# A change to a kernel

A Trainium2 kernel in raw Bass. Each change is traced through the code before it is run; then its result is given, and at the end why.

## The inputs

From the reference program:

~~~python
kernel_name = 'mk_seq_postln_d1_jaxref_r8_6c5482'
~~~

The reference program's inputs, by name, type and shape:

~~~text
L0_attn_x: float32 [32, 256, 128]
L0_attn_W_attn: float32 [384, 128]
L0_attn_W_proj: float32 [128, 128]
L0_attn_lora_attn_A: float32 [128, 64]
L0_attn_lora_attn_B: float32 [64, 384]
L0_attn_lora_proj_A: float32 [128, 64]
L0_attn_lora_proj_B: float32 [64, 128]
L0_attn_bn_gamma: float32 [384]
L0_attn_bn_beta: float32 [384]
L0_ffn_router_ln_scale: float32 [128]
L0_ffn_router_ln_bias: float32 [128]
L0_ffn_router_w: float32 [8, 128]
L0_ffn_router_b: float32 [8]
L0_ffn_expert_ln_scale: float32 [8, 128]
L0_ffn_expert_ln_bias: float32 [8, 128]
L0_ffn_w1: float32 [8, 512, 128]
L0_ffn_b1: float32 [8, 512]
L0_ffn_w2: float32 [8, 128, 512]
L0_ffn_b2: float32 [8, 128]
~~~

## The kernel

This version passes the check below. Parts that the changes do not touch are left out, as marked.

~~~python
from contextlib import ExitStack
import concourse.bass as bass
from concourse import mybir
F32 = mybir.dt.float32
BF16 = mybir.dt.bfloat16
F16 = mybir.dt.float16
I32 = mybir.dt.int32
U32 = mybir.dt.uint32
ALU = mybir.AluOpType
ACT = mybir.ActivationFunctionType
AXX = mybir.AxisListType.X
P = 128
MASKED = -1e30
EPS_BN = 1e-5
EPS_POST = 1e-5
EPS_FFN = 1e-6
RSQRT_GUESS = float(0x5F3759DF)
RSQRT_OPS = 14
class Progress:
    def __init__(self, eng, sem):
        self.eng, self.sem, self.base, self.n = eng, sem, 0, 0
    def did(self, ins):
        ins.then_inc(self.sem, 1)
        self.n += 1
    def settle(self):
        self.eng.wait_ge(self.sem, self.base + self.n)
def wait(eng, sem, value):
    if isinstance(value, int) and value <= 0:
        return
    eng.wait_ge(sem, value)
def run_steps(eng, step, total, unroll, front, back, progress=None, per_step=0):
    loops = (total - front - back) // unroll
    for k in range(front):
        step(k, k % unroll, k // unroll, k)
    if loops:
        start = progress.n if progress else 0
        with eng.Fori(0, loops) as i:
            if progress:
                progress.base = eng.snap(i * (unroll * per_step))
            for j in range(front, front + unroll):
                step(eng.snap(i * unroll + j), j % unroll, eng.snap(i + j // unroll), None)
            if progress:
                assert progress.n - start == unroll * per_step, (progress.n - start, unroll * per_step)
        if progress:
            progress.base, progress.n = 0, start + loops * unroll * per_step
    for k in range(front + loops * unroll, total):
        step(k, k % unroll, k // unroll, k)
def build(nc, x, w_attn, w_proj, la_a, la_b, lp_a, lp_b, gamma, beta, r_ls, r_lb, r_w, r_b,
          e_ls, e_lb, w1, b1, w2, b2, out):
    NB, T, C = x.shape
    E, H, _ = w1.shape
    R = la_a.shape[1]
    HC = H // P
    NTOK = NB * T
    NT = NTOK // P
    TPB = T // P
    CAP = NTOK + P
    DUMMY = E * CAP
    NTILE = 2 * NT + E - 1 + 1
    NTILE += NTILE % 2
    assert C == P and TPB == 2
    queue = nc.dram_tensor("queue", [DUMMY + E * P, P], F32, kind="Internal").ap()
    yrows = nc.dram_tensor("yrows", [NTILE * P, P], F32, kind="Internal").ap()
    with ExitStack() as ctx:
        def sb(name, shape, dt=F32):
            return ctx.enter_context(nc.sbuf_tensor(name, shape, dt))
        def sem(name):
            return ctx.enter_context(nc.semaphore(name))
        bank = [ctx.enter_context(nc.psum_tensor(f"bank{i}", [P, 512], F32)) for i in range(8)]
# ... lines 70 to 74 left out
        oh_all = sb("oh_all", [P, NT, 2, E])
        pos_all = sb("pos_all", [P, NT, 2], I32)
# ... lines 77 to 79 left out
        def late(shape):
            n, at = 1, late_used[0]
            for d in shape[1:]:
                n *= d
            late_used[0] += n
            assert late_used[0] <= NTOK
            names = "abcd"[:len(shape) - 1]
            return xT[:, at:at + n].rearrange(f"p ({' '.join(names)}) -> p {' '.join(names)}",
                                              **dict(zip(names, shape[1:])))
        ident = sb("ident", [P, P])
        ident_b = sb("ident_b", [P, P], BF16)
        mask_b = sb("mask_b", [P, P], BF16)
        before = sb("before", [P, P], F16)
# ... lines 93 to 98 left out
        iota_e = sb("iota_e", [P, E])
        part = sb("part", [P, 1])
        one_col = sb("one_col", [P, 1])
        s_const, s_par, s_go = sem("s_const"), sem("s_par"), sem("s_go")
        s_pe, s_dve, s_act, s_pool = sem("s_pe"), sem("s_dve"), sem("s_act"), sem("s_pool")
        CH, RING = 4, 4
        NCH = NT // CH
# ... lines 106 to 131 left out
        MT = sb("MT", [P, P])
# ... lines 133 to 139 left out
        RW = sb("RW", [P, E])
# ... lines 141 to 149 left out
        U = 4
        xTs = sb("xTs", [P, 2, T])
        zT = sb("zT", [P, 2, T])
        vs = sb("vs", [P, U, TPB, P])
        nmax, rsum = sb("nmax", [P, 2, TPB]), sb("rsum", [P, U, TPB])
        rinv = sb("rinv", [P, 2, TPB])
        pr = sb("pr", [P, 2, 3, P])
        prT = sb("prT", [P, 2, 3, P])
        st6, mv = sb("st6", [P, TPB, 6]), sb("mv", [P, 2, TPB, 2])
        vv = sb("vv", [P, 2, 2, TPB])
        lnv = sb("lnv", [P, 2, 2, TPB])
        rr_all = sb("rr_all", [P, NB, 2, TPB])
        xh = sb("xh", [P, U, TPB, P])
        xhT = sb("xhT", [P, 2, TPB, P])
        mx8 = sb("mx8", [P, TPB, 8])
        ix8 = sb("ix8", [P, TPB, 8], U32)
        m_sum = sb("m_sum", [P, 2, TPB, E], F16)
        base_h = sb("base_h", [P, TPB, E], F16)
        ohc = sb("ohc", [P, TPB, 2, E])
        ohr = sb("ohr", [P, TPB, 2, E])
        pos_i = sb("pos_i", [P, U, TPB, 2], I32)
        (s_xts, s_z, s_v, s_zs, s_vs, s_sc, s_mx, s_p, s_pt, s_pts, s_y, s_xh, s_xht, s_xhts,
         s_lg, s_oh, s_rk, s_pos, s_vv, s_ln, s_rr, s_yr) = [sem(n) for n in (
            "s_xts", "s_z", "s_v", "s_zs", "s_vs", "s_sc", "s_mx", "s_p", "s_pt", "s_pts", "s_y", "s_xh",
            "s_xht", "s_xhts", "s_lg", "s_oh", "s_rk", "s_pos", "s_vv", "s_ln", "s_rr", "s_yr")]
        s_scat = [sem(f"s_scat{i}") for i in range(U)]
        cnt = sb("cnt", [P, E])
        tiles, incl, tb0 = sb("tiles", [P, E]), sb("incl", [P, E]), sb("tb0", [P, E])
        ebase = sb("ebase", [P, E])
        shift = sb("shift", [P, E + 1])
        e_iota = sb("e_iota", [1, E + 1])
# ... lines 181 to 192 left out
        gd = sb("gd", [P, NT])
        s_tot, s_tab, s_pad, s_padd, s_zero, s_gd, s_ge, s_gates = [sem(n) for n in (
            "s_tot", "s_tab", "s_pad", "s_padd", "s_zero", "s_gd", "s_ge", "s_gates")]
        XR = 4
# ... lines 197 to 214 left out
        N_PARAM = 14
        s_own_dve, s_own_pool = sem("s_own_dve"), sem("s_own_pool")
        def own_wait(eng, s_own):
            eng.sem_inc(s_own, 1)
        out_v = out.rearrange("b (j p) c -> b p j c", p=P)
        block = ctx.enter_context(nc.Block())
        @block.sync
        def _(sp):
            def load_chunk(c, slot):
                sp.dma_start(xin[:, slot, :, 0:P], x_chunks[c]).then_inc(s_xin[slot], 16)
            for c in range(RING):
                load_chunk(c, c)
            with nc.allow_non_contiguous_dma(reason="small parameters, transposed"):
                for dst, src in ((wa[:], w_attn.rearrange("(i a) c -> i a c", a=3)), (wp[:], w_proj),
# ... lines 229 to 234 left out
                    sp.dma_start(dst, src).then_inc(s_par, 16)
            sp.dma_start(b2_bc[:], b2.partition_broadcast(P)).then_inc(s_go, 16)
            with sp.Fori(1, NCH // RING) as i:
                for j in range(RING):
# ... lines 239 to 242 left out
            sp.dma_start(queue[DUMMY:DUMMY + E * P, :].rearrange("(a p) c -> p a c", p=P),
                         zeros[:, :].unsqueeze(1).to_broadcast([P, E, P])).then_inc(s_zero, 16)
            def load_expert(e, slot):
                wait(sp, s_w2t, e - 1)
                wait(sp, s_w1f, e - 1)
                sp.dma_start(w1n[:, slot], w1[e].rearrange("(k p) d -> p k d", p=P)).then_inc(s_w[slot], 16)
                sp.dma_start(w2n[:, slot], w2[e]).then_inc(s_w[slot], 16)
                sp.dma_start(b1r[:, slot], b1[e].unsqueeze(0)).then_inc(s_w[slot], 16)
            for e in range(2):
                load_expert(e, e)
# ... lines 253 to 255 left out
            for q in range(U):
                sp.wait_ge(s_scat[q], 16 * 2 * TPB * (NB // U))
            sp.wait_ge(s_padd, 16 * E)
            sp.wait_ge(s_zero, 16)
            sp.wait_ge(s_tab, 1)
            def load_rows(j, slot):
                wait(sp, s_gt, j - XR + 1)
                row = sp.value_load(tab_row[0:1, bass.ds(j, 1)], min_val=0, max_val=DUMMY + (E - 1) * P)
                sp.dma_start(xg[:, slot], queue[bass.ds(row, P), :]).then_inc(s_xg[slot], 16)
            def ffn_step(k, slot, use, known):
                if known is None or known < NTILE:
                    load_rows(k, slot)
                if known is None or known >= 4:
                    j = k - 4
                    wait(sp, s_ys, j + 1)
                    sp.dma_start(yrows[bass.ds(j * P, P), :], ysb[:, slot]).then_inc(s_yo[slot], 16)
            run_steps(sp, ffn_step, NTILE + 4, XR, 4, 4)
            def store_step(b, slot, use, known):
                wait(sp, s_os, b + 1)
                sp.dma_start(out_v[b], osb[:, slot]).then_inc(s_out[slot], 16)
# ... lines 276 to 279 left out
        def _(pool):
# ... lines 281 to 317 left out
            def scatter_step(b, q, use, known):
                wait(pool, s_pos, b + 1)
                own_wait(pool, s_own_pool)
                for t in range(TPB):
                    for c in range(2):
                        pool.indirect_dma_start(
                            out=queue, out_offset=bass.IndirectOffsetOnAxis(pos_i[:, q, t, c:c + 1], 0),
                            in_=xh[:, q, t, :], in_offset=None).then_inc(s_scat[q], 16)
            run_steps(pool, scatter_step, NB, U, 0, 0)
            pool.wait_ge(s_pad, 1)
# ... lines 328 to 330 left out
            for q in range(XR):
                n = len(range(q, NTILE, XR))
                pool.wait_ge(s_yo[q], 16 * n)
            def gather_step(b, q, use, known):
                s = q % 2
                wait(pool, s_comb, b - 1)
                pool.tensor_copy(yidx[:, s], ypos[:, bass.ds(b * TPB, TPB), :]).then_inc(s_yi, 1)
                wait(pool, s_yi, b + 1)
                own_wait(pool, s_own_pool)
                for t in range(TPB):
                    for c in range(2):
                        pool.indirect_dma_start(
                            out=gy[:, s, t, c, :], out_offset=None, in_=yrows,
                            in_offset=bass.IndirectOffsetOnAxis(yidx[:, s, t, c:c + 1], 0)).then_inc(s_gy[s], 16)
# ... lines 345 to 347 left out
        def _(pe):
# ... lines 349 to 351 left out
            def gram_zero(start):
                return mm(gram, zeros[:], xin[:, 0, 0, 0:P + 1], start=start, stop=not start)
            pe.wait_ge(s_xin[0], 16)
            gram_zero(True)
            def chunk_step(k, q, use, known):
                pe.wait_ge(s_xin[q], use * 16 + 16)
                wait(pe, s_ev[q % 2], use * 2 + q // 2)
                for t in range(CH):
                    tr(bank[q % 2][:, t * P:(t + 1) * P], xin[:, q, t, 0:P], ident[:])
                for t in range(CH):
                    last = mm(gram, xin[:, q, t, 0:P], xin[:, q, t, 0:P + 1], start=False, stop=False)
                last.then_inc(s_t1, 1)
            run_steps(pe, chunk_step, NCH, RING, RING, 0)
            gram_zero(False)
            def round_opens(r):
                wait(pe, s_fold_dve, r)
# ... lines 368 to 370 left out
            tr(bank[0][0:R, 0:P], aA[:], ident[:])
            tr(bank[0][0:R, P:2 * P], pA[:], ident[:]).then_inc(s_fold_pe, 1)
            round_opens(1)
            mm(bank[1][:, 0:3 * P], aAT[:], aB[:], start=True, stop=True)
            mm(bank[2][:, 0:P], wp[:], ident[:], start=True, stop=False)
            mm(bank[2][:, 0:P], pB[:], pAT[:], start=False, stop=True)
            mm(bank[3][0:1, 0:P], cov[:, P:P + 1], ident[:], start=True, stop=True).then_inc(s_fold_pe, 1)
            round_opens(2)
            for a in range(3):
# ... lines 380 to 385 left out
            for g in range(3):
                last = mm(bank[1][:, g * (P + 1):(g + 1) * (P + 1)], wmT[:, g * P:(g + 1) * P], cov[:],
                          start=True, stop=True)
            last.then_inc(s_fold_pe, 1)
            round_opens(4)
            mm(bank[2][:, 0:P], wn[:, 0, :], wn[:, 1, :], start=True, stop=True)
# ... lines 392 to 394 left out
            mm(bank[3][:, 2 * P:2 * P + E], rl_bc[:], rwT[:], start=True, stop=False)
            mm(bank[3][:, 2 * P:2 * P + E], inv_c[:], rb[:], start=False, stop=True).then_inc(s_fold_pe, 1)
            round_opens(5)
            def expert_step(e, q, use, known):
                pe.wait_ge(s_w[q], use * 48 + 48)
                wait(pe, s_w1c, e - 1)
                wait(pe, s_w2c, e - 1)
                for h in range(HC):
                    last = tr(bank[q][:, h * P:(h + 1) * P], w1n[:, q, h, :], ident[:])
                last.then_inc(s_w1t, 1)
                for h in range(HC):
                    last = tr(bank[2 + q][:, h * P:(h + 1) * P], w2n[:, q, h * P:(h + 1) * P], ident[:])
                last.then_inc(s_w2t, 1)
                pe.wait_ge(s_w1c, e + 1)
                pe.wait_ge(s_lbc, e + 1)
                wait(pe, s_w1o, e - 1)
                mm(bank[4 + q][:], l_bc[:, q, :], w1raw[:, q, :], start=True, stop=False)
                mm(bank[4 + q][:], inv_c[:], b1r[:, q, :], start=False, stop=True).then_inc(s_w1f, 1)
            run_steps(pe, expert_step, E, 2, 2, 0)
            pe.wait_ge(s_w2c, E)
            pe.wait_ge(s_w1o, E)
            pe.wait_ge(s_fold_dve, 5)
            tally = bank[7][:, 0:TPB * E]
            def add(t, weights, m, **kw):
                return mm(bank[7][:, t * E:(t + 1) * E], weights[:], m, skip_group_check=True, **kw)
            mm(tally, ones_h[:], base_h[:].rearrange("p t e -> p (t e)"), start=True, stop=False,
               skip_group_check=True)
            def rank_rest(s):
                for t in range(TPB):
                    add(t, not_before, m_sum[:, s, t, :], start=False, stop=False)
                return add(0, ones_h, m_sum[:, s, 1, :], start=False, stop=False)
            def z_and_v(b, s, q):
                pe.wait_ge(s_xts, b + 1)
                wait(pe, s_zs, b)
                mm(bank[0][:, 0:T], MT[:], xTs[:, s, :], start=True, stop=True).then_inc(s_z, 1)
                wait(pe, s_vs, b)
                for t in range(TPB):
                    o = bank[1][:, t * P:(t + 1) * P]
                    mm(o, ones_b[:], cv3[:], start=True, stop=False)
                    last = mm(o, xTs[:, s, t * P:(t + 1) * P], wvvT[:], start=False, stop=True)
                last.then_inc(s_v, 1)
            def attend_step(k, q, use, known):
                has = {d: known is None or 0 <= known - d < NB for d in (-1, 0, 1, 3, 4)}
                if known == 0:
                    z_and_v(0, 0, 0)
                if has[0]:
                    b, s = k, q % 2
                    pe.wait_ge(s_zs, b + 1)
                    wait(pe, s_p, b - 1)
                    sc = bank[2 + s]
                    mm(sc[:, 0:P], ident_b[:], mask_b[:], start=True, stop=False)
                    mm(sc[:, 0:P], zT[:, s, 0:P], xTs[:, s, 0:P], start=False, stop=True)
                    mm(sc[:, P:2 * P], zT[:, s, P:T], xTs[:, s, 0:P], start=True, stop=True)
                    mm(sc[:, 2 * P:3 * P], ident_b[:], mask_b[:], start=True, stop=False)
                    mm(sc[:, 2 * P:3 * P], zT[:, s, P:T], xTs[:, s, P:T], start=False,
                       stop=True).then_inc(s_sc, 1)
                if has[4]:
                    b, s = k - 4, q % 2
                    pe.wait_ge(s_xhts, b + 1)
                    for t in range(TPB):
                        last = mm(bank[6][:, T + t * E:T + (t + 1) * E], xhT[:, s, t, :], RW[:],
                                  start=True, stop=True)
                    last.then_inc(s_lg, 1)
                if has[1]:
                    b, s = k - 1, (q - 1) % 2
                    pe.wait_ge(s_p, b + 1)
                    wait(pe, s_pts, b)
                    for n in range(3):
                        last = tr(bank[4][:, n * P:(n + 1) * P], pr[:, s, n, :], ident[:])
                    last.then_inc(s_pt, 1)
                if has[-1]:
                    z_and_v(k + 1, (q + 1) % 2, q + 1)
                if has[1]:
                    b, s = k - 1, (q - 1) % 2
                    pe.wait_ge(s_pts, b + 1)
                    pe.wait_ge(s_vs, b + 1)
                    wait(pe, s_yr, b)
                    v0, v1 = vs[:, (q - 1) % U, 0, :], vs[:, (q - 1) % U, 1, :]
                    mm(bank[5][:, 0:P], prT[:, s, 0, :], v0, start=True, stop=True)
                    mm(bank[5][:, P:T], prT[:, s, 1, :], v0, start=True, stop=False)
                    mm(bank[5][:, P:T], prT[:, s, 2, :], v1, start=False, stop=True).then_inc(s_y, 1)
                if has[4]:
                    b, s = k - 4, q % 2
                    pe.wait_ge(s_oh, b + 1)
                    wait(pe, s_pos, b)
                    if known is None or known > 4:
                        rank_rest(1 - s)
                    add(0, before, m_sum[:, s, 0, :], start=False, stop=False)
                    add(1, ones_h, m_sum[:, s, 0, :], start=False, stop=False)
                    add(1, before, m_sum[:, s, 1, :], start=False, stop=False).then_inc(s_rk, 1)
                if has[3]:
                    b = k - 3
                    pe.wait_ge(s_xh, b + 1)
                    wait(pe, s_xhts, b)
                    wait(pe, s_oh, b)
                    for t in range(TPB):
                        last = tr(bank[6][:, t * P:(t + 1) * P], xh[:, (q - 3) % U, t, :], ident[:])
                    last.then_inc(s_xht, 1)
            run_steps(pe, attend_step, NB + 4, U, 5, 4)
            pe.wait_ge(s_pos, NB)
            rank_rest((NB - 1) % 2).then_inc(s_tot, 1)
            pe.wait_ge(s_tab, 1)
            def ffn_step(k, q, use, known):
                if known is None or known < NTILE:
                    pe.wait_ge(s_xg[q], use * 16 + 16)
                    wait(pe, s_gts, k - 1)
                    tr(bank[q % 2][:, 0:P], xg[:, q, :], ident[:]).then_inc(s_gt, 1)
                if known is None or 0 <= known - 1 < NTILE:
                    j, s = k - 1, (q - 1) % 2
                    pe.wait_ge(s_gts, j + 1)
                    pe.wait_ge(s_w1s, j + 1)
                    wait(pe, s_hs, j - 1)
                    for h in range(HC):
                        last = mm(bank[2 + s][:, h * P:(h + 1) * P], w1c[:, s, h * P:(h + 1) * P], xgT[:, s, :],
                                  start=True, stop=True)
                    last.then_inc(s_h, 1)
                if known is None or 0 <= known - 2 < NTILE:
                    j, s = k - 2, q % 2
                    e = pe.value_load(tab_e[0:1, bass.ds(j, 1)], min_val=0, max_val=E - 1)
                    pe.wait_ge(s_hs, j + 1)
                    wait(pe, s_ys, j - 1)
                    for h in range(HC):
                        last = mm(bank[4 + s][:, 0:P], hs[:, s, h, :],
                                  w2T[:, bass.ds(e, 1), h, :].rearrange("p a d -> p (a d)"),
                                  start=(h == 0), stop=(h == HC - 1))
                    last.then_inc(s_yy, 1)
            run_steps(pe, ffn_step, NTILE + 2, XR, 4, 2)
        @block.scalar
        def _(act):
            def cp(out_, in_, bias=0.0):
                return act.activation(out_, in_, ACT.Identity, bias=bias)
            act.wait_ge(s_const, 1)
            with act.Fori(0, NCH // 2) as i:
                act.wait_ge(s_t1, i * 2 + 1)
                cp(xT[:, bass.ds(i * (2 * CH * P), CH * P)], bank[0][:]).then_inc(s_ev[0], 1)
            def expert_step(e, q, use, known):
                act.wait_ge(s_w1t, e + 1)
                wait(act, s_w1o, e - 1)
                cp(w1raw[:, q, :], bank[q][:]).then_inc(s_w1c, 1)
                act.wait_ge(s_w2t, e + 1)
                cp(w2T[:, bass.ds(e, 1), :, :].rearrange("p a h d -> p (a h d)"), bank[2 + q][:]).then_inc(s_w2c, 1)
            run_steps(act, expert_step, E, 2, 2, 0)
            act.preload_act_table_set("natural_log_exp_and_others")
# ... lines 538 to 540 left out
            def copy_xT(b, s):
                wait(act, s_sc, b - 1)
                cp(xTs[:, s, :], xT[:, bass.ds(b * T, T)]).then_inc(s_xts, 1)
            def copy_z_v(b, q):
                act.wait_ge(s_z, b + 1)
                wait(act, s_sc, b - 1)
                cp(zT[:, q % 2, :], bank[0][:, 0:T], bias=u_z[:]).then_inc(s_zs, 1)
                act.wait_ge(s_v, b + 1)
                wait(act, s_y, b - U + 1)
                cp(vs[:, q % U].rearrange("p t c -> p (t c)"), bank[1][:, 0:T]).then_inc(s_vs, 1)
            def attend_step(k, q, use, known):
                has = {d: known is None or 0 <= known - d < NB for d in (-2, -1, 0, 1, 3, 4)}
                if known == 0:
                    copy_xT(0, 0)
                    copy_xT(1, 1)
                    copy_z_v(0, 0)
                if has[4]:
                    b, s = k - 4, q % 2
                    act.wait_ge(s_xht, b + 1)
                    wait(act, s_lg, b - 1)
                    cp(xhT[:, s].rearrange("p t c -> p (t c)"), bank[6][:, 0:T], bias=one_col[:]).then_inc(s_xhts, 1)
                if has[3]:
                    b, s = k - 3, (q - 3) % 2
                    act.wait_ge(s_vv, b + 1)
                    act.activation(lnv[:, s], vv[:, s], ACT.Ln).then_inc(s_ln, 1)
                    act.wait_ge(s_ln, b + 1)
                    act.activation(rr_all[:, bass.ds(b, 1), :, :].rearrange("p a n t -> p (a n) t"), lnv[:, s], ACT.Exp,
                                   scale=-0.5).then_inc(s_rr, 1)
                if has[0]:
                    b, s = k, q % 2
                    act.wait_ge(s_mx, b + 1)
                    wait(act, s_pt, b - 1)
                    wait(act, s_yr, b - U + 1)
                    act.activation(pr[:, s, 0, :], bank[2 + s][:, 0:P], ACT.Exp, bias=nmax[:, s, 0:1],
                                   accum_out=rsum[:, q % U, 0:1])
                    act.activation(pr[:, s, 1:3, :].rearrange("p t c -> p (t c)"), bank[2 + s][:, P:3 * P], ACT.Exp,
                                   bias=nmax[:, s, 1:2], accum_out=rsum[:, q % U, 1:2]).then_inc(s_p, 1)
                if has[1]:
                    b, s = k - 1, (q - 1) % 2
                    act.wait_ge(s_pt, b + 1)
                    wait(act, s_y, b - 1)
                    cp(prT[:, s].rearrange("p t c -> p (t c)"), bank[4][:, 0:3 * P]).then_inc(s_pts, 1)
                if has[-1]:
                    copy_z_v(k + 1, q + 1)
                if has[-2]:
                    copy_xT(k + 2, q % 2)
            run_steps(act, attend_step, NB + 4, U, 5, 4)
            act.wait_ge(s_gd, 1)
            act.activation(gates[:, :, 1], gd[:], ACT.Exp).then_inc(s_ge, 1)
            def ffn_step(k, q, use, known):
                if known is None or known < NTILE:
                    act.wait_ge(s_gt, k + 1)
                    wait(act, s_h, k - 1)
                    cp(xgT[:, q % 2, :], bank[q % 2][:, 0:P], bias=one_col[:]).then_inc(s_gts, 1)
                if known is None or 0 <= known - 1 < NTILE:
                    j, s = k - 1, (q - 1) % 2
                    act.wait_ge(s_h, j + 1)
                    wait(act, s_yy, j - 1)
                    act.activation(hs[:, s].rearrange("p h t -> p (h t)"), bank[2 + s][:], ACT.Gelu).then_inc(s_hs, 1)
            run_steps(act, ffn_step, NTILE + 1, 2, 4, 1)
        @block.vector
        def _(v):
            pg = Progress(v, s_dve)
            def op(ins):
                pg.did(ins)
# ... lines 606 to 620 left out
            with v.Fori(0, NCH // 2) as i:
                v.wait_ge(s_t1, i * 2 + 2)
                v.tensor_copy(xT[:, bass.ds(i * (2 * CH * P) + CH * P, CH * P)], bank[1][:]).then_inc(s_ev[1], 1)
            v.wait_ge(s_fold_pe, 1)
            v.wait_ge(s_par, 16 * N_PARAM)
# ... lines 626 to 690 left out
            v.sem_inc(s_fold_dve, 1)
            def expert_step(e, q, use, known):
                wait(v, s_w1f, e - 1)
                v.tensor_scalar(l_bc[:, q, :], ones[:], el_d[:, bass.ds(e, 1)], None, ALU.mult).then_inc(s_lbc, 1)
                v.wait_ge(s_w1f, e + 1)
                v.scalar_tensor_tensor(out=w1T[:, bass.ds(e, 1), :].rearrange("p a h -> p (a h)"),
                                       in0=w1raw[:, q, :], scalar=els[:, bass.ds(e, 1)], in1=bank[4 + q][:],
                                       op0=ALU.mult, op1=ALU.add).then_inc(s_w1o, 1)
            run_steps(v, expert_step, E, 2, 2, 0)
            v.wait_ge(s_cp1, NCH)
            lgb = bank[6][:, T:T + TPB * E].rearrange("p (t e) -> p t e", e=E)
            rkb = bank[7][:, 0:TPB * E].rearrange("p (t e) -> p t e", e=E)
            def x_row(b, t):
                return x_all[:, bass.ds(b * TPB + t, 1), :].rearrange("p a c -> p (a c)")
            def attend_step(k, q, use, known):
                has = {d: known is None or 0 <= known - d < NB for d in (0, 1, 2, 3, 4)}
                if has[0]:
                    b, s = k, q % 2
                    v.wait_ge(s_sc, b + 1)
                    wait(v, s_p, b - 1)
                    v.tensor_reduce(nmax[:, s, 0:1], bank[2 + s][:, 0:P], AXX, ALU.max, negate=True)
                    v.tensor_reduce(nmax[:, s, 1:2], bank[2 + s][:, P:3 * P], AXX, ALU.max,
                                    negate=True).then_inc(s_mx, 1)
                b2, q2, s2 = k - 2, (q - 2) % U, q % 2
                b4, q4, s4 = k - 4, q, q % 2
                if has[2]:
                    v.wait_ge(s_y, b2 + 1)
                    for t in range(TPB):
                        last = v.scalar_tensor_tensor(
                            out=x_row(b2, t), in0=bank[5][:, t * P:(t + 1) * P], scalar=rinv[:, s2, t:t + 1],
                            in1=x_row(b2, t), op0=ALU.mult, op1=ALU.add)
                    last.then_inc(s_yr, 1)
                if has[4]:
                    v.wait_ge(s_lg, b4 + 1)
                    own_wait(v, s_own_dve)
                    for t in range(TPB):
                        op(v.max(mx8[:, t, :], lgb[:, t, :]))
                    pg.settle()
                    op(v.tensor_tensor(gd[:, bass.ds(b4 * TPB, TPB)], mx8[:, :, 1], mx8[:, :, 0], ALU.subtract))
                    for t in range(TPB):
                        op(v.max_index(ix8[:, t, :], mx8[:, t, :], lgb[:, t, :]))
                if has[2]:
                    if not has[4]:
                        v.wait_ge(s_yr, b2 + 1)
                    for t in range(TPB):
                        op(v.bn_stats(st6[:, t, :], x_row(b2, t)))
                pg.settle()
                if has[4]:
                    op(v.tensor_tensor(ohc[:], iota_e[:].unsqueeze(1).to_broadcast([P, TPB * 2, E]),
                                       ix8[:, :, 0:2].unsqueeze(3).to_broadcast([P, TPB, 2, E]), ALU.is_equal))
                if has[1]:
                    v.wait_ge(s_p, k)
                    op(v.reciprocal(rinv[:, (q - 1) % 2, :], rsum[:, (q - 1) % U, :]))
                if has[2]:
                    for t in range(TPB):
                        op(v.bn_aggr(mv[:, s2, t, :], st6[:, t, :]))
                pg.settle()
                if has[4]:
                    v.tensor_tensor(m_sum[:, s4], ohc[:, :, 0, :], ohc[:, :, 1, :], ALU.add).then_inc(s_oh, 1)
                if has[2]:
                    op(v.tensor_scalar(vv[:, s2, 0, :], mv[:, s2, :, 1], EPS_POST, None, ALU.add))
                    v.tensor_scalar(vv[:, s2, 1, :], mv[:, s2, :, 1], 1.0 + EPS_FFN, EPS_POST * EPS_FFN, ALU.mult,
                                    ALU.add).then_inc(s_vv, 1)
                if has[4]:
                    op(v.tensor_copy(oh_all[:, bass.ds(b4 * TPB, TPB), :, :], ohc[:]))
                if has[3]:
                    b, slot = k - 3, (q - 3) % U
                    v.wait_ge(s_rr, b + 1)
                    wait(v, s_scat[slot], (use if q == 3 else use - 1) * (16 * 2 * TPB))
                    for t in range(TPB):
                        last = v.tensor_scalar(xh[:, slot, t, :], x_row(b, t), mv[:, (q - 3) % 2, t, 0:1],
                                               rr_all[:, bass.ds(b, 1), 1, t], ALU.subtract, ALU.mult)
                    last.then_inc(s_xh, 1)
                if has[4]:
                    v.wait_ge(s_rk, b4 + 1)
                    op(v.tensor_tensor(ohr[:], ohc[:], rkb.unsqueeze(2).to_broadcast([P, TPB, 2, E]), ALU.mult))
                    pg.settle()
                    with nc.allow_low_precision(reason="whole numbers below 2**24"):
                        op(v.tensor_reduce(pos_all[:, bass.ds(b4 * TPB, TPB), :], ohr[:], AXX, ALU.add))
                        v.tensor_reduce(pos_i[:, q4], ohr[:], AXX, ALU.add).then_inc(s_pos, 1)
            PER_STEP = 2 + 3 + 2 + 1 + 1 + 2 + 1 + 1 + 2
            run_steps(v, attend_step, NB + 4, U, 8, 4, progress=pg, per_step=PER_STEP)
            v.sem_inc(s_gd, 1)
            v.wait_ge(s_tot, 1)
            ends = bank[7][:, 0:E]
            op(v.tensor_scalar(padf[:], ends, part[:], None, ALU.add))
            op(v.tensor_tensor(cnt[:], ends, ebase[:], ALU.subtract))
            pg.settle()
# ... lines 779 to 825 left out
            v.wait_ge(s_go, 16)
            def ffn_step(k, q, use, known):
                if known is None or known < NTILE:
                    e = v.value_load(tab_e[0:1, bass.ds(k, 1)], min_val=0, max_val=E - 1)
                    wait(v, s_h, k - 1)
                    v.tensor_copy(w1c[:, q % 2, :], w1T[:, bass.ds(e, 1), :].rearrange("p a h -> p (a h)")
                                  ).then_inc(s_w1s, 1)
                if known is None or 0 <= known - 2 < NTILE:
                    j, s, slot = k - 2, q % 2, (q - 2) % XR
                    e = v.value_load(tab_e[0:1, bass.ds(j, 1)], min_val=0, max_val=E - 1)
                    v.wait_ge(s_yy, j + 1)
                    wait(v, s_yo[slot], (use if q >= 2 else use - 1) * 16)
                    v.tensor_tensor(ysb[:, slot, :], bank[4 + s][:, 0:P],
                                    b2_bc[:, bass.ds(e, 1), :].rearrange("p a c -> p (a c)"), ALU.add
                                    ).then_inc(s_ys, 1)
            run_steps(v, ffn_step, NTILE + 2, XR, 6, 2)
            def comb_step(b, q, use, known):
                s = q % 2
                for t in range(TPB):
                    op(v.tensor_scalar(acc[:, s, t, :], x_all[:, bass.ds(b * TPB + t, 1), :].rearrange("p a c -> p (a c)"),
                                       rr_all[:, bass.ds(b, 1), 0, t], None, ALU.mult))
                pg.settle()
                v.wait_ge(s_gy[s], (use * 2 + q // 2) * 64 + 64)
                for c in range(2):
                    for t in range(TPB):
# ... lines 851 to 858 left out
                pg.settle()
                own_wait(v, s_own_dve)
                for t in range(TPB):
                    op(v.bn_aggr(mv7[:, t, :], st7[:, t, :]))
# ... lines 863 to 865 left out
                rsqrt(r7[:], v7[:], t7i[:], t7[:])
                wait(v, s_out[q], use * 16)
                v.tensor_scalar(osb[:, q, 0, :], acc[:, s, 0, :], mv7[:, 0, 0:1], r7[:, 0:1], ALU.subtract, ALU.mult)
                v.tensor_scalar(osb[:, q, 1, :], acc[:, s, 1, :], mv7[:, 1, 0:1], r7[:, 1:2], ALU.subtract,
                                ALU.mult).then_inc(s_os, 1)
            run_steps(v, comb_step, NB, 4, 4, 0, progress=pg, per_step=11 + RSQRT_OPS)
NAMES = ("x", "W_attn", "W_proj", "lora_attn_A", "lora_attn_B", "lora_proj_A", "lora_proj_B", "bn_gamma", "bn_beta")
FFN_NAMES = ("router_ln_scale", "router_ln_bias", "router_w", "router_b", "expert_ln_scale", "expert_ln_bias",
             "w1", "b1", "w2", "b2")
def kernel(**inputs):
# ... lines 876 to 880 left out
    for name in ["L0_attn_" + n for n in NAMES] + ["L0_ffn_" + n for n in FFN_NAMES]:
        a = np.ascontiguousarray(inputs[name])
        arrays[name] = a
        args.append(nc.dram_tensor(name, a.shape, mybir.dt.from_np(a.dtype), kind="ExternalInput").ap())
    shape = inputs["L0_attn_x"].shape
    out = nc.dram_tensor("out", shape, F32, kind="ExternalOutput").ap()
# ... lines 887 to 890 left out
~~~

## The check

Each version is built for the chip and then run in the instruction-level simulator with its race detector on. The run must end, and the outputs must be finite and agree with the reference within bounds. A version can fail by a data race, a semaphore race, a deadlock, NaN or inf, wrong values, a read of memory that it has not written, or a refusal by the build. The simulator fills memory that was never written with NaN and refuses most reads of bytes that still belong to an earlier tile.

## Change 1, to the kernel above

~~~diff
--- before.py
+++ after.py
@@ -165,13 +165,12 @@
         ix8 = sb("ix8", [P, TPB, 8], U32)
         m_sum = sb("m_sum", [P, 2, TPB, E], F16)
         base_h = sb("base_h", [P, TPB, E], F16)
-        ohc = sb("ohc", [P, TPB, 2, E])
         ohr = sb("ohr", [P, TPB, 2, E])
         pos_i = sb("pos_i", [P, U, TPB, 2], I32)
         (s_xts, s_z, s_v, s_zs, s_vs, s_sc, s_mx, s_p, s_pt, s_pts, s_y, s_xh, s_xht, s_xhts,
-         s_lg, s_oh, s_rk, s_pos, s_vv, s_ln, s_rr, s_yr) = [sem(n) for n in (
+         s_lg, s_oh, s_rk, s_pos, s_vv, s_ln, s_rr, s_yr, s_lr) = [sem(n) for n in (
             "s_xts", "s_z", "s_v", "s_zs", "s_vs", "s_sc", "s_mx", "s_p", "s_pt", "s_pts", "s_y", "s_xh",
-            "s_xht", "s_xhts", "s_lg", "s_oh", "s_rk", "s_pos", "s_vv", "s_ln", "s_rr", "s_yr")]
+            "s_xht", "s_xhts", "s_lg", "s_oh", "s_rk", "s_pos", "s_vv", "s_ln", "s_rr", "s_yr", "s_lr")]
         s_scat = [sem(f"s_scat{i}") for i in range(U)]
         cnt = sb("cnt", [P, E])
         tiles, incl, tb0 = sb("tiles", [P, E]), sb("incl", [P, E]), sb("tb0", [P, E])
@@ -415,6 +414,7 @@
             pe.wait_ge(s_w1o, E)
             pe.wait_ge(s_fold_dve, 5)
             tally = bank[7][:, 0:TPB * E]
+            logits = bank[5][:, T:T + TPB * E]
             def add(t, weights, m, **kw):
                 return mm(bank[7][:, t * E:(t + 1) * E], weights[:], m, skip_group_check=True, **kw)
             mm(tally, ones_h[:], base_h[:].rearrange("p t e -> p (t e)"), start=True, stop=False,
@@ -433,28 +433,20 @@
                     mm(o, ones_b[:], cv3[:], start=True, stop=False)
                     last = mm(o, xTs[:, s, t * P:(t + 1) * P], wvvT[:], start=False, stop=True)
                 last.then_inc(s_v, 1)
+            def scores(b, s):
+                pe.wait_ge(s_zs, b + 1)
+                wait(pe, s_p, b - 1)
+                sc = bank[2 + s]
+                mm(sc[:, 0:P], ident_b[:], mask_b[:], start=True, stop=False)
+                mm(sc[:, 0:P], zT[:, s, 0:P], xTs[:, s, 0:P], start=False, stop=True)
+                mm(sc[:, P:2 * P], zT[:, s, P:T], xTs[:, s, 0:P], start=True, stop=True)
+                mm(sc[:, 2 * P:3 * P], ident_b[:], mask_b[:], start=True, stop=False)
+                mm(sc[:, 2 * P:3 * P], zT[:, s, P:T], xTs[:, s, P:T], start=False, stop=True).then_inc(s_sc, 1)
             def attend_step(k, q, use, known):
-                has = {d: known is None or 0 <= known - d < NB for d in (-1, 0, 1, 3, 4)}
+                has = {d: known is None or 0 <= known - d < NB for d in (-1, 1, 3, 4)}
                 if known == 0:
                     z_and_v(0, 0, 0)
-                if has[0]:
-                    b, s = k, q % 2
-                    pe.wait_ge(s_zs, b + 1)
-                    wait(pe, s_p, b - 1)
-                    sc = bank[2 + s]
-                    mm(sc[:, 0:P], ident_b[:], mask_b[:], start=True, stop=False)
-                    mm(sc[:, 0:P], zT[:, s, 0:P], xTs[:, s, 0:P], start=False, stop=True)
-                    mm(sc[:, P:2 * P], zT[:, s, P:T], xTs[:, s, 0:P], start=True, stop=True)
-                    mm(sc[:, 2 * P:3 * P], ident_b[:], mask_b[:], start=True, stop=False)
-                    mm(sc[:, 2 * P:3 * P], zT[:, s, P:T], xTs[:, s, P:T], start=False,
-                       stop=True).then_inc(s_sc, 1)
-                if has[4]:
-                    b, s = k - 4, q % 2
-                    pe.wait_ge(s_xhts, b + 1)
-                    for t in range(TPB):
-                        last = mm(bank[6][:, T + t * E:T + (t + 1) * E], xhT[:, s, t, :], RW[:],
-                                  start=True, stop=True)
-                    last.then_inc(s_lg, 1)
+                    scores(0, 0)
                 if has[1]:
                     b, s = k - 1, (q - 1) % 2
                     pe.wait_ge(s_p, b + 1)
@@ -464,15 +456,33 @@
                     last.then_inc(s_pt, 1)
                 if has[-1]:
                     z_and_v(k + 1, (q + 1) % 2, q + 1)
+                if has[3]:
+                    b = k - 3
+                    pe.wait_ge(s_xh, b + 1)
+                    wait(pe, s_xhts, b)
+                    for t in range(TPB):
+                        last = tr(bank[6][:, t * P:(t + 1) * P], xh[:, (q - 3) % U, t, :], ident[:])
+                    last.then_inc(s_xht, 1)
+                if has[-1]:
+                    scores(k + 1, (q + 1) % 2)
                 if has[1]:
                     b, s = k - 1, (q - 1) % 2
                     pe.wait_ge(s_pts, b + 1)
                     pe.wait_ge(s_vs, b + 1)
                     wait(pe, s_yr, b)
+                    wait(pe, s_lr, b - 2)
                     v0, v1 = vs[:, (q - 1) % U, 0, :], vs[:, (q - 1) % U, 1, :]
                     mm(bank[5][:, 0:P], prT[:, s, 0, :], v0, start=True, stop=True)
                     mm(bank[5][:, P:T], prT[:, s, 1, :], v0, start=True, stop=False)
                     mm(bank[5][:, P:T], prT[:, s, 2, :], v1, start=False, stop=True).then_inc(s_y, 1)
+                if has[3]:
+                    b, s = k - 3, (q - 3) % 2
+                    pe.wait_ge(s_xhts, b + 1)
+                    wait(pe, s_lr, b)
+                    for t in range(TPB):
+                        last = mm(logits[:, t * E:(t + 1) * E], xhT[:, s, t, :], RW[:],
+                                  start=True, stop=True)
+                    last.then_inc(s_lg, 1)
                 if has[4]:
                     b, s = k - 4, q % 2
                     pe.wait_ge(s_oh, b + 1)
@@ -482,14 +492,6 @@
                     add(0, before, m_sum[:, s, 0, :], start=False, stop=False)
                     add(1, ones_h, m_sum[:, s, 0, :], start=False, stop=False)
                     add(1, before, m_sum[:, s, 1, :], start=False, stop=False).then_inc(s_rk, 1)
-                if has[3]:
-                    b = k - 3
-                    pe.wait_ge(s_xh, b + 1)
-                    wait(pe, s_xhts, b)
-                    wait(pe, s_oh, b)
-                    for t in range(TPB):
-                        last = tr(bank[6][:, t * P:(t + 1) * P], xh[:, (q - 3) % U, t, :], ident[:])
-                    last.then_inc(s_xht, 1)
             run_steps(pe, attend_step, NB + 4, U, 5, 4)
             pe.wait_ge(s_pos, NB)
             rank_rest((NB - 1) % 2).then_inc(s_tot, 1)
@@ -549,23 +551,11 @@
                 wait(act, s_y, b - U + 1)
                 cp(vs[:, q % U].rearrange("p t c -> p (t c)"), bank[1][:, 0:T]).then_inc(s_vs, 1)
             def attend_step(k, q, use, known):
-                has = {d: known is None or 0 <= known - d < NB for d in (-2, -1, 0, 1, 3, 4)}
+                has = {d: known is None or 0 <= known - d < NB for d in (-2, -1, 0, 1, 2, 3)}
                 if known == 0:
                     copy_xT(0, 0)
                     copy_xT(1, 1)
                     copy_z_v(0, 0)
-                if has[4]:
-                    b, s = k - 4, q % 2
-                    act.wait_ge(s_xht, b + 1)
-                    wait(act, s_lg, b - 1)
-                    cp(xhT[:, s].rearrange("p t c -> p (t c)"), bank[6][:, 0:T], bias=one_col[:]).then_inc(s_xhts, 1)
-                if has[3]:
-                    b, s = k - 3, (q - 3) % 2
-                    act.wait_ge(s_vv, b + 1)
-                    act.activation(lnv[:, s], vv[:, s], ACT.Ln).then_inc(s_ln, 1)
-                    act.wait_ge(s_ln, b + 1)
-                    act.activation(rr_all[:, bass.ds(b, 1), :, :].rearrange("p a n t -> p (a n) t"), lnv[:, s], ACT.Exp,
-                                   scale=-0.5).then_inc(s_rr, 1)
                 if has[0]:
                     b, s = k, q % 2
                     act.wait_ge(s_mx, b + 1)
@@ -582,9 +572,21 @@
                     cp(prT[:, s].rearrange("p t c -> p (t c)"), bank[4][:, 0:3 * P]).then_inc(s_pts, 1)
                 if has[-1]:
                     copy_z_v(k + 1, q + 1)
+                if has[3]:
+                    b, s = k - 3, (q - 3) % 2
+                    act.wait_ge(s_xht, b + 1)
+                    wait(act, s_lg, b - 1)
+                    cp(xhT[:, s].rearrange("p t c -> p (t c)"), bank[6][:, 0:T], bias=one_col[:]).then_inc(s_xhts, 1)
                 if has[-2]:
                     copy_xT(k + 2, q % 2)
-            run_steps(act, attend_step, NB + 4, U, 5, 4)
+                if has[2]:
+                    b, s = k - 2, q % 2
+                    act.wait_ge(s_vv, b + 1)
+                    act.activation(lnv[:, s], vv[:, s], ACT.Ln).then_inc(s_ln, 1)
+                    act.wait_ge(s_ln, b + 1)
+                    act.activation(rr_all[:, bass.ds(b, 1), :, :].rearrange("p a n t -> p (a n) t"), lnv[:, s], ACT.Exp,
+                                   scale=-0.5).then_inc(s_rr, 1)
+            run_steps(act, attend_step, NB + 3, U, 5, 3)
             act.wait_ge(s_gd, 1)
             act.activation(gates[:, :, 1], gd[:], ACT.Exp).then_inc(s_ge, 1)
             def ffn_step(k, q, use, known):
@@ -698,12 +700,17 @@
                                        op0=ALU.mult, op1=ALU.add).then_inc(s_w1o, 1)
             run_steps(v, expert_step, E, 2, 2, 0)
             v.wait_ge(s_cp1, NCH)
-            lgb = bank[6][:, T:T + TPB * E].rearrange("p (t e) -> p t e", e=E)
+            lgb = bank[5][:, T:T + TPB * E].rearrange("p (t e) -> p t e", e=E)
             rkb = bank[7][:, 0:TPB * E].rearrange("p (t e) -> p t e", e=E)
             def x_row(b, t):
                 return x_all[:, bass.ds(b * TPB + t, 1), :].rearrange("p a c -> p (a c)")
             def attend_step(k, q, use, known):
-                has = {d: known is None or 0 <= known - d < NB for d in (0, 1, 2, 3, 4)}
+                has = {d: known is None or 0 <= known - d < NB for d in (0, 1, 2, 3, 4, 5)}
+                b2, q2, s2 = k - 2, (q - 2) % U, q % 2
+                b4, s4 = k - 4, q % 2
+                b5, q5 = k - 5, (q - 5) % U
+                def one_hots(b):
+                    return oh_all[:, bass.ds(b * TPB, TPB), :, :]
                 if has[0]:
                     b, s = k, q % 2
                     v.wait_ge(s_sc, b + 1)
@@ -711,48 +718,6 @@
                     v.tensor_reduce(nmax[:, s, 0:1], bank[2 + s][:, 0:P], AXX, ALU.max, negate=True)
                     v.tensor_reduce(nmax[:, s, 1:2], bank[2 + s][:, P:3 * P], AXX, ALU.max,
                                     negate=True).then_inc(s_mx, 1)
-                b2, q2, s2 = k - 2, (q - 2) % U, q % 2
-                b4, q4, s4 = k - 4, q, q % 2
-                if has[2]:
-                    v.wait_ge(s_y, b2 + 1)
-                    for t in range(TPB):
-                        last = v.scalar_tensor_tensor(
-                            out=x_row(b2, t), in0=bank[5][:, t * P:(t + 1) * P], scalar=rinv[:, s2, t:t + 1],
-                            in1=x_row(b2, t), op0=ALU.mult, op1=ALU.add)
-                    last.then_inc(s_yr, 1)
-                if has[4]:
-                    v.wait_ge(s_lg, b4 + 1)
-                    own_wait(v, s_own_dve)
-                    for t in range(TPB):
-                        op(v.max(mx8[:, t, :], lgb[:, t, :]))
-                    pg.settle()
-                    op(v.tensor_tensor(gd[:, bass.ds(b4 * TPB, TPB)], mx8[:, :, 1], mx8[:, :, 0], ALU.subtract))
-                    for t in range(TPB):
-                        op(v.max_index(ix8[:, t, :], mx8[:, t, :], lgb[:, t, :]))
-                if has[2]:
-                    if not has[4]:
-                        v.wait_ge(s_yr, b2 + 1)
-                    for t in range(TPB):
-                        op(v.bn_stats(st6[:, t, :], x_row(b2, t)))
-                pg.settle()
-                if has[4]:
-                    op(v.tensor_tensor(ohc[:], iota_e[:].unsqueeze(1).to_broadcast([P, TPB * 2, E]),
-                                       ix8[:, :, 0:2].unsqueeze(3).to_broadcast([P, TPB, 2, E]), ALU.is_equal))
-                if has[1]:
-                    v.wait_ge(s_p, k)
-                    op(v.reciprocal(rinv[:, (q - 1) % 2, :], rsum[:, (q - 1) % U, :]))
-                if has[2]:
-                    for t in range(TPB):
-                        op(v.bn_aggr(mv[:, s2, t, :], st6[:, t, :]))
-                pg.settle()
-                if has[4]:
-                    v.tensor_tensor(m_sum[:, s4], ohc[:, :, 0, :], ohc[:, :, 1, :], ALU.add).then_inc(s_oh, 1)
-                if has[2]:
-                    op(v.tensor_scalar(vv[:, s2, 0, :], mv[:, s2, :, 1], EPS_POST, None, ALU.add))
-                    v.tensor_scalar(vv[:, s2, 1, :], mv[:, s2, :, 1], 1.0 + EPS_FFN, EPS_POST * EPS_FFN, ALU.mult,
-                                    ALU.add).then_inc(s_vv, 1)
-                if has[4]:
-                    op(v.tensor_copy(oh_all[:, bass.ds(b4 * TPB, TPB), :, :], ohc[:]))
                 if has[3]:
                     b, slot = k - 3, (q - 3) % U
                     v.wait_ge(s_rr, b + 1)
@@ -762,14 +727,55 @@
                                                rr_all[:, bass.ds(b, 1), 1, t], ALU.subtract, ALU.mult)
                     last.then_inc(s_xh, 1)
                 if has[4]:
-                    v.wait_ge(s_rk, b4 + 1)
-                    op(v.tensor_tensor(ohr[:], ohc[:], rkb.unsqueeze(2).to_broadcast([P, TPB, 2, E]), ALU.mult))
-                    pg.settle()
+                    v.wait_ge(s_lg, b4 + 1)
+                if has[2]:
+                    v.wait_ge(s_y, b2 + 1)
+                    for t in range(TPB):
+                        last = v.scalar_tensor_tensor(
+                            out=x_row(b2, t), in0=bank[5][:, t * P:(t + 1) * P], scalar=rinv[:, s2, t:t + 1],
+                            in1=x_row(b2, t), op0=ALU.mult, op1=ALU.add)
+                    last.then_inc(s_yr, 1)
+                if has[5]:
+                    v.wait_ge(s_rk, b5 + 1)
+                    op(v.tensor_tensor(ohr[:], one_hots(b5), rkb.unsqueeze(2).to_broadcast([P, TPB, 2, E]), ALU.mult))
+                if has[4]:
+                    for t in range(TPB):
+                        op(v.max(mx8[:, t, :], lgb[:, t, :]))
+                pg.settle()
+                if has[5]:
                     with nc.allow_low_precision(reason="whole numbers below 2**24"):
-                        op(v.tensor_reduce(pos_all[:, bass.ds(b4 * TPB, TPB), :], ohr[:], AXX, ALU.add))
-                        v.tensor_reduce(pos_i[:, q4], ohr[:], AXX, ALU.add).then_inc(s_pos, 1)
-            PER_STEP = 2 + 3 + 2 + 1 + 1 + 2 + 1 + 1 + 2
-            run_steps(v, attend_step, NB + 4, U, 8, 4, progress=pg, per_step=PER_STEP)
+                        op(v.tensor_reduce(pos_all[:, bass.ds(b5 * TPB, TPB), :], ohr[:], AXX, ALU.add))
+                        v.tensor_reduce(pos_i[:, q5], ohr[:], AXX, ALU.add).then_inc(s_pos, 1)
+                if has[4]:
+                    for t in range(TPB):
+                        op(v.max_index(ix8[:, t, :], mx8[:, t, :], lgb[:, t, :]))
+                    v.tensor_tensor(gd[:, bass.ds(b4 * TPB, TPB)], mx8[:, :, 1], mx8[:, :, 0],
+                                    ALU.subtract).then_inc(s_lr, 1)
+                if has[2]:
+                    if not has[4]:
+                        v.wait_ge(s_yr, b2 + 1)
+                    for t in range(TPB):
+                        op(v.bn_stats(st6[:, t, :], x_row(b2, t)))
+                pg.settle()
+                if has[4]:
+                    op(v.tensor_tensor(one_hots(b4), iota_e[:].unsqueeze(1).unsqueeze(1).to_broadcast([P, TPB, 2, E]),
+                                       ix8[:, :, 0:2].unsqueeze(3).to_broadcast([P, TPB, 2, E]), ALU.is_equal))
+                if has[1]:
+                    v.wait_ge(s_p, k)
+                    op(v.reciprocal(rinv[:, (q - 1) % 2, :], rsum[:, (q - 1) % U, :]))
+                if has[2]:
+                    for t in range(TPB):
+                        op(v.bn_aggr(mv[:, s2, t, :], st6[:, t, :]))
+                pg.settle()
+                if has[4]:
+                    v.tensor_tensor(m_sum[:, s4], oh_all[:, bass.ds(b4 * TPB, TPB), 0, :],
+                                    oh_all[:, bass.ds(b4 * TPB, TPB), 1, :], ALU.add).then_inc(s_oh, 1)
+                if has[2]:
+                    op(v.tensor_scalar(vv[:, s2, 0, :], mv[:, s2, :, 1], EPS_POST, None, ALU.add))
+                    v.tensor_scalar(vv[:, s2, 1, :], mv[:, s2, :, 1], 1.0 + EPS_FFN, EPS_POST * EPS_FFN, ALU.mult,
+                                    ALU.add).then_inc(s_vv, 1)
+            PER_STEP = 1 + 2 + 1 + 2 + 2 + 1 + 1 + 2 + 1
+            run_steps(v, attend_step, NB + 5, U, 8, 5, progress=pg, per_step=PER_STEP)
             v.sem_inc(s_gd, 1)
             v.wait_ge(s_tot, 1)
             ends = bank[7][:, 0:E]
~~~

### Trace

1. The hunks in order.
   - Allocation: drops `ohc`, adds semaphore `s_lr`.
   - PE: names `logits = bank[5][:, T:T+TPB*E]`. `scores` becomes a helper issued for block k+1. `tr` of `xh` (bank 6) moves before `scores`. The logits go to bank 5 at k-3, after y, with waits on `s_lr`. The removed waits are `s_oh` before the transpose and the old block's `s_xhts` placement.
   - ACT: the `xhT` copy moves from k-4 to k-3, `Ln`/`Exp` from k-3 to k-2, the total to NB+3 and back to 3.
   - DVE: `lgb` in bank 5, `xh` first, ranks at k-5, one-hots straight into `oh_all`, `gd` increments `s_lr`, `own_wait` dropped, new `PER_STEP`, total NB+5 and back 5.

2. Loop bounds, with NB = 4m (the sync engine's `NB // U` needs that).
   - PE: (NB+4-9)//4 = m-2 trips, k = 5..NB-4. ACT: (NB+3-8)//4, the same range.
   - DVE: (NB+5-13)//4 = m-2 trips, k = 8..NB-1. With `known` None every `has` must hold: k-5 ≥ 3 and k < NB, so it does.
   - ACT's largest prefetch in the loop is k+2 = NB-2. PE's is k+1 = NB-3. Both are in range.
   - ACT's last block is k-3 = NB-1 at k = NB+2. DVE's is k-5 = NB-1 at k = NB+4.

3. `PER_STEP`. The `op` calls are `ohr` 1, `max` 2, `pos_all` 1, `max_index` 2, `bn_stats` 2, one-hots 1, `reciprocal` 1, `bn_aggr` 2, `vv` 1. That is 13; the constant sums to 13, so the assertion holds. `gd`, `m_sum`, `pos_i` and `xh` use their own semaphores.

4. Bank 5 is now shared by y and the logits. Can PE write it while DVE reads it? The Trainium skill's PSUM page says two engines on one bank and quadrant collide even at disjoint columns.
   - At PE step k: y(k-1) waits `s_yr` ≥ k-1 and `s_lr` ≥ k-3; then logits(k-3) waits `s_lr` ≥ k-3.
   - At DVE step k: `v.wait_ge(s_lg, b4 + 1)`, that is k-3, comes before the read of y(k-2). So logits(k-4), the last bank-5 write of PE step k-1, is finished first.
   - y(k-1) then cannot start until `s_yr` reaches k-1 (STT of k-2 done) and `s_lr` reaches k-3 (`gd` of k-4, behind both `max_index` reads).
   - k=3: logits(0) follow y(2), which waited `s_yr` ≥ 2; y(2) is read at DVE step 4 only after `s_lg` ≥ 1.
   - Tail, k=NB+1: there is no y, and logits(NB-2) wait `s_lr` ≥ NB-2, which is `gd`(NB-3) in DVE step NB+1, queued behind the read of y(NB-1). DVE is strict FIFO and later ops are settled between, so the bank is quiet.

5. Accumulation in bank 5. y's second group opens with `start=True` and closes before the logits begin, on the same in-order PE. The logits' `start=True` clears bits, not data, and nothing later adds to y. Columns 256 to 256+2E lie beside y. The expert phase's use of bank 5 is closed by `pe.wait_ge(s_w1o, E)`; the FFN reuse comes after `s_tab`.

6. Bank 6 and `xhT`. The transpose(k-3) waits `s_xhts` ≥ k-3, so the copy of block k-4 is over; DVE no longer reads bank 6, which covers the dropped `s_oh` wait. The ACT copy(k-3) waits `s_xht` ≥ k-2 and `s_lg` ≥ k-4, so logits(k-5), the same parity, have been read. Slots `(q-3)%2` agree on both engines.

7. Ranks. DVE at k reads bank 7 for k-5 after `s_rk` ≥ k-4. PE's rank(k-4) waits `s_pos` ≥ k-4, raised by `pos_i`(k-5), which follows the settled `ohr`. `m_sum` slot k%2 last held block k-6; its last reader is `rank_rest` inside rank(k-5), covered by that `s_rk` wait ahead of the new write. `pos_i[:, (q-5)%U]` equals block mod 4, the slot the scatter reads. Its reuse at step b+9 follows the `s_scat` wait for that slot at step b+7; pos(b) is published at b+5, earlier.

8. Is there a cycle?
   - DVE step k needs scores(k), y(k-2), logits(k-4), rank(k-5): all PE step k-1. It needs `s_rr` ≥ k-2 from ACT step k-1 and `s_p` ≥ k from exp(k-1), also ACT step k-1.
   - ACT step k-1 ends with ln(k-3), needing `s_vv` ≥ k-2 from DVE step k-1.
   - PE step k's transposes need xh(k-3), early in DVE step k. scores(k+1) need ACT's z(k+1), after exp(k), after nmax(k), again early.
   - y(k-1) needs prT(k-1) and STT(k-2). Logits need ACT copy(k-3), whose predecessor z/v(k+1) was already issued by PE. Rank(k-4) needs `m_sum` of DVE step k, which waits on no PE work of step k.
   - Start: `scores(0, 0)` waits `s_zs` ≥ 1 from `copy_z_v(0, 0)`, fed by `z_and_v(0,...)` before it. At k=3, xh(0) waits `s_rr` ≥ 1 from ACT step 2. Every edge points to earlier work.

9. Earlier scores and their buffers. scores(k+1) wait `s_p` ≥ k, so exp(k-1), same bank, is finished. `copy_xT(k+2)` waits `s_sc` ≥ k+1, so xTs slot k%2 has been used by both z/v(k) and scores(k). zT for k+1 waits `s_sc` ≥ k. `vs` for k+1 waits `s_y` ≥ k-2, freeing slot k-3.

10. DVE read-after-write; the skill says same-engine results need a semaphore. `max` → settle → `max_index`, `gd`. `ix8` → settle → one-hots. One-hots → settle → `m_sum` and next step's `ohr`. `ohr` → settle → reduces. x rows: with `has[4]`, the settle after `max` lies behind the STT; otherwise `s_yr` is waited. `mv` for xh(k-3) was settled in step k-1 and is in the other parity from this step's `bn_aggr`. `vv` parity k is overwritten at k+2, after `s_rr` ≥ k-1 at step k+1. `gd` lost its `op`, yet later settles at NB+3 and NB+4 lie behind it before `v.sem_inc(s_gd, 1)`.

11. Operands. `iota_e` becomes [P,1,1,E] broadcast to [P,TPB,2,E], matching `ix8` and `oh_all`: three free dims. `m_sum` reads [P,TPB,E] slices. SBUF shrinks. All dtypes match the old `ohc`.

12. The dropped `own_wait` only executes `sem_inc` on `s_own_dve`, which no printed line waits on. `max` now always follows an STT or `ohr` rather than a bare wait. At k=4, without `has[5]`, `max_index` stands directly behind a settle. The printed lines do not show that the builder objects to that; this remains a small residual doubt.

13. Weighing: no ordering hole was found. The riskiest new access is DVE's y read in bank 5 beside PE's logits write, closed by `v.wait_ge(s_lg, b4 + 1)` ahead of the STT, with `wait(pe, s_lr, b)` on the other side. The version is expected to pass.

Verdict before the run: it passes the check (chance of passing: 86 in 100).

### Result

The version passed the check.

## Why change 1 passed

A near version failed with a data race:

~~~text
PsumBankConflict: PSUM bank conflict (core 0): DVE READ(bank5) and the earlier PE WRITE(bank5) both use PSUM bank 5, partitions 0-31, and nothing orders them: the earlier instruction is PE instruction #306 and engine DVE is only synchronized with PE instructions through #304.
Prior Instruction I-1015 :  PE Matmult out=[dt.float32@bank5_set+264:[[512, 128], [1, 8]]] in=[dt.float32@RW_set:[[8, 128], [1, 8]], dt.float32@xhT_set+128:[[512, 128], [1, 128]]] start_tensor_calc=True stop_tensor_calc=True tile_size=(128, 128) tile_position=(0, 0)  update:S[s_lg]++1
[cut]
~~~

From that version to this one:

~~~diff
--- before.py
+++ after.py
@@ -727,4 +727,6 @@
                                                rr_all[:, bass.ds(b, 1), 1, t], ALU.subtract, ALU.mult)
                     last.then_inc(s_xh, 1)
+                if has[4]:
+                    v.wait_ge(s_lg, b4 + 1)
                 if has[2]:
                     v.wait_ge(s_y, b2 + 1)
@@ -738,6 +740,4 @@
                     op(v.tensor_tensor(ohr[:], one_hots(b5), rkb.unsqueeze(2).to_broadcast([P, TPB, 2, E]), ALU.mult))
                 if has[4]:
-                    v.wait_ge(s_lg, b4 + 1)
-                    own_wait(v, s_own_dve)
                     for t in range(TPB):
                         op(v.max(mx8[:, t, :], lgb[:, t, :]))
~~~

The weak place is bank 5, which now holds y in its first 256 columns and the logits beside them. The skill's PSUM page says two engines on one bank and quadrant collide even at disjoint columns, so DVE's y read must never overlap PE's logits write.

`v.wait_ge(s_lg, b4 + 1)` before the `scalar_tensor_tensor` reads keeps them apart. At DVE step k it waits for logits(k-4), the last bank-5 write of PE step k-1. In the other direction, y(k-1) waits on `s_yr` and `s_lr`, and logits(k-3) on `s_lr`, so PE writes nothing more there until those reads and the `max_index` reads are over.

The near version placed the same wait after the y reads, where only `s_y` ordered them. Its message names a PE write at `bank5_set+264` that updates `s_lg`: the second logits matmul, columns 256+8 onward. DVE was synchronized only through PE #304, likely the y matmul that raises `s_y`, while the write is #306. The DVE read is likely the `scalar_tensor_tensor`; the cut message does not name it. Moving the wait ahead of that read is the difference that bears on the conflict.

The trace in hindsight. The forecast was right. Step 4 decided it: it placed `s_lg` ≥ k-3 before the read of y(k-2), and `s_yr` ≥ k-1 with `s_lr` ≥ k-3 before the next bank-5 writes; the near version lacked the first of these, and the diff leaves the PE waits alone. Recounted: `PER_STEP` 13, m-2 loop trips on PE, ACT and DVE, and the semaphore values of steps 6 to 10 all agree with the code. The result settles step 12's doubt for build and simulator: `max_index` directly behind a settle, with `own_wait` gone there, is accepted. It does not settle the chip.

To carry over. When a change moves a matmul result into a PSUM bank and quadrant that another engine already reads, check that the reader waits for the new write before its next read of any column there, and that the writer waits for all the reads that come before it.
